# A change to a kernel

A Trainium2 kernel in raw Bass. Each change is traced through the code before it is run; then its result is given, and at the end why.

## The inputs

From the reference program:

~~~python
kernel_name = 'mk_metaformer_d1_conv_nchw256_r2_3d605d'
~~~

The reference program's inputs, by name, type and shape:

~~~text
x: float32 [16, 128, 32, 32]
L0_conv_m1_Win: float32 [2048, 1024]
L0_conv_m1_convw: float32 [1024, 1, 4]
L0_conv_m1_convb: float32 [1024]
L0_conv_m1_Wx: float32 [68, 1024]
L0_conv_m1_Wdt: float32 [1024, 64]
L0_conv_m1_bdt: float32 [1024]
L0_conv_m1_Alog: float32 [1024, 2]
L0_conv_m1_D: float32 [1024]
L0_conv_m1_Wout: float32 [1024, 1024]
L0_conv_m2_Win: float32 [2048, 1024]
L0_conv_m2_convw: float32 [1024, 1, 4]
L0_conv_m2_convb: float32 [1024]
L0_conv_m2_Wx: float32 [68, 1024]
L0_conv_m2_Wdt: float32 [1024, 64]
L0_conv_m2_bdt: float32 [1024]
L0_conv_m2_Alog: float32 [1024, 2]
L0_conv_m2_D: float32 [1024]
L0_conv_m2_Wout: float32 [1024, 1024]
L0_conv_ln1_g: float32 [1024]
L0_conv_ln1_b: float32 [1024]
L0_conv_ln2_g: float32 [1024]
L0_conv_ln2_b: float32 [1024]
L0_conv_W_mid: float32 [128, 128]
L0_conv_W_spa: float32 [1024, 1024]
L0_conv_b_spa: float32 [1024]
L0_conv_W_res: float32 [128, 128]
L0_ffn_W_gat: float32 [128, 16]
L0_ffn_att_src: float32 [4, 4]
L0_ffn_att_dst: float32 [4, 4]
L0_ffn_b_gat: float32 [16]
L0_ffn_ln_gamma: float32 [16]
L0_ffn_ln_beta: float32 [16]
L0_ffn_W1: float32 [4, 128, 256]
L0_ffn_b1: float32 [4, 256]
L0_ffn_W2: float32 [4, 256, 128]
L0_ffn_b2: float32 [4, 128]
L0_ffn_edge_index: int32 [2, 524288]
~~~

## The kernel

This version passes the check below. Parts that the changes do not touch are left out, as marked.

~~~python
from contextlib import ExitStack
import concourse.bass as bass
from concourse import mybir
ALU = mybir.AluOpType
ACT = mybir.ActivationFunctionType
AX = mybir.AxisListType
F32 = mybir.dt.float32
BF16 = mybir.dt.bfloat16
I32 = mybir.dt.int32
P = 128
LOG_P = 7
B, C, S = 16, 128, 1024
NT = B * C
KC = S // P
DTR, NST, DCONV = 64, 2, 4
XD = DTR + 2 * NST
QW = 512
NQ = NT // QW
HALF = S // QW
# ... lines 20 to 23 left out
HEADS, EXP = 4, 4
H16 = HEADS * EXP
# ... lines 26 to 40 left out
ROW = H16 + 2 * HEADS
TR = 256
SUMS = HEADS * (EXP + 1)
class Chain:
    def __init__(self, eng, sem, base=0):
        self.eng, self.sem, self.base, self.n = eng, sem, base, 0
    def mark(self, ins):
        self.n += 1
        ins.then_inc(self.sem, 1)
        return self.n
    def wait(self, mark):
        self.eng.wait_ge(self.sem, self.base + mark)
    def __call__(self, ins, wait_apart=None):
        self.n += 1
        ins.then_inc(self.sem, 1)
        if wait_apart:
            wait_apart(self.eng, (self.sem, self.base + self.n))
        else:
            self.eng.wait_ge(self.sem, self.base + self.n)
    def end(self, per):
        assert self.n == per, (self.n, per)
# ... lines 62 to 91 left out
WIN, WOUT = 3, 4
PAIRS = 16
NQ_ALL = B * S // QW
SLOTS = 7
# ... lines 96 to 99 left out
def sort_places(plan):
    stages, groups = {}, {}
    tick, turn, last = 0, 0, None
    def place(n):
        return (n // PRE_TICKS - B, n % PRE_TICKS) if n < B * PRE_TICKS else divmod(n - B * PRE_TICKS, TICKS)
    for n, (kind, _, _) in enumerate(plan):
        if kind == TURN:
            t, q = last
            first = PACKETS * (t + 1) + TURN_LAG[min(q, TICKS - 1)]
            for g in range(KF // QW):
                groups[divmod(first + g, PACKETS)] = (turn, g)
            turn += 1
            tick = B * PRE_TICKS + TICKS * (t + 2) + (1 if q >= TICKS - 1 else 0)
        elif kind == FLIP:
            stages.setdefault(last, []).append(n)
        else:
            last = place(tick)
            stages.setdefault(last, []).append(n)
            tick += 1
    return stages, groups
def unit_chunks(t, y):
    s, d = divmod(t - OUT_AT, KC)
    at = UNITS * d + UNITS // 3 * y
    return [4 * KC * s + u for u in range(at, at + UNITS // 3) if u < 4 * KC and 0 <= s < NI]
# ... lines 124 to 132 stand in the diff
            return (where or ctx).enter_context(nc.psum_tensor(name, shape, dt))
        sorted_d, first_d, len_d, sums_d, r_d, sz_d, xt_d, v_d, tab_d = (
            scr[k] for k in ("sorted", "first", "len", "sums", "r", "sz", "xt", "v", "tab"))
        s_passed = sem("s_passed")
        def wait_apart(eng, *waits):
            for sem_, n in waits:
                eng.wait_ge(sem_, n)
            eng.sem_inc(s_passed, 1)
        ident = sb("ident", [P, P], F32)
        eps5 = sb("eps5", [P, 1], F32)
        eps6 = sb("eps6", [P, 1], F32)
# ... lines 144 to 147 left out
        x_in = a["x"].rearrange("b c h w -> b c (h w)")
        plan = sort_plan()
        stages, groups = sort_places(plan)
        turns = [n for n, step in enumerate(plan) if step[0] == TURN]
        done_at = [0]
        for kind, _, _ in plan:
            done_at.append(done_at[-1] + {UP: 4, BOTH: 4, FLIP: 2, TURN: 0}[kind])
        def keys_in(n):
            return sum(1 for kind, _, _ in plan[:n] if kind != FLIP) % 2
        def half_done(n, half):
            kind, s, _ = plan[n - 1]
            return done_at[n - 1] + (done_at[n] - done_at[n - 1]) // 2 * (half + 1) if s == LOG_F - 1 else done_at[n]
        with ExitStack() as st, nc.Block() as block:
            w = [{k: a[f"m{m}_{k}"] for k in ("WinT", "convw", "convb", "WxT", "WdtT", "bdt", "Alog", "D", "WoutT")}
# ... lines 162 to 165 left out
            w_in = sb("w_in", [P, WIN, KC, P], F32, st)
            w_out = sb("w_out", [P, WOUT, S], F32, st)
# ... lines 168 to 172 left out
            area = sb("area", [P, 5, S], F32, st)
# ... lines 174 to 187 left out
            stats = sb("stats", [P, HALF, 6], F32, st)
# ... lines 189 to 203 left out
            in_ps = ps("in_ps", [P, 2, QW], F32, st)
            dt_ps = ps("dt_ps", [P, QW], F32, st)
            turn_ps = ps("turn_ps", [P, QW], F32, st)
            out_ps = ps("out_ps", [P, 4, QW], F32, st)
            relu, soft, dec0, dec1, dtu = ([temps[:, i, x, :] for x in range(2)] for i in range(5))
            w_res = bc[:, 0, 0:P]
            b_spa = temps[0:1, 0].rearrange("p x n -> p (x n)")
            w_spa = act[:, 0:2].rearrange("p x k n -> p (x k n)").rearrange("p (k n) -> p k n", n=S)
            xin = [area[:, n, :] for n in (0, 1)]
            r1 = area[:, 2, :]
            r2 = [area[:, n, :] for n in (3, 4)]
            ln_g, ln_b, sn = (area[:, n, :] for n in range(3))
            xo = [area[:, n, :] for n in (3, 4)]
            raw = [act[:, 2].rearrange("p k n -> p (k n)").bitcast(I32),
# ... lines 218 to 278 stand in the diff
                return per * s + (1 if jj == 0 else 1 + 2 * NST + jj) if b is None else per * s + (2 + b if b >= 0 else 0)
            def layer(s):
                return s // NQ
            ends = [image_end(n) for n in range(2 * B)]
            firsts_at = {(e, (1, 2, 4, 2)[n % 4]): n for n, e in enumerate(ends)}
            roots_at = {(e + (n % 4 == 2), (1, 2, 0, 2)[n % 4]): n for n, e in enumerate(ends)}
            seconds_at = {(e + (n % 4 > 0), (3, 0, 2, 0)[n % 4]): n for n, e in enumerate(ends)}
            mids_at = {(e + 1 + (n % 4 == 2), (3, 6, 3, 6)[n % 4]): n for n, e in enumerate(ends[:B])}
            outs_at = {e + 1 + (n % 4 == 2): n for n, e in enumerate(ends)}
            rests_at = {e - (n % 4 != 2): n for n, e in enumerate(ends) if n >= B}
            search = KC * (NI - 1) + KC + 2
# ... lines 290 to 296 left out
            @block.sync
            def _(sp):
                def load_in(n):
                    if n < 2 * NJ:
                        j, z = divmod(n, 2)
                        if n >= WIN:
                            was_j, was_z = divmod(n - WIN, 2)
                            sp.wait_ge((s_mx, s_mz)[was_z], was_j + 1)
                        at = (j % KC) * P + z * S
                        sp.dma_start(w_in[:, n % WIN], w[layer(j // KC)]["WinT"].rearrange("(k p) n -> p k n", p=P)
                                     [:, :, at:at + P]).then_inc(s_win[n % WIN], 16)
                def load_out(c):
                    if c < KC * 2 * B:
                        if c >= WOUT:
                            sp.wait_ge(s_oc, c - WOUT + 1)
                        k = c % KC
                        sp.dma_start(w_out[:, c % WOUT], w[c // (KC * B)]["WoutT"][k * P:(k + 1) * P, :])\
                            .then_inc(s_wout[c % WOUT], 16)
                def load_dt(j):
                    if 0 <= j < NJ:
                        if j >= 2:
                            sp.wait_ge(s_dtm, dt_use(j - 2) + 1)
                        at = (j % KC) * P
                        sp.dma_start(w_dt[:, j % 2], w[layer(j // KC)]["WdtT"][:, at:at + P]).then_inc(s_wdt[j % 2], 16)
                def load_x(m):
                    sp.dma_start(w_x[:], w[m]["WxT"].rearrange("(k p) n -> p k n", p=P)).then_inc(s_wx, 16)
                def load_ln(m):
                    for to, name in ((ln_g, "g"), (ln_b, "b")):
                        sp.dma_start(to, a[f"ln{m + 1}_{name}"].rearrange("(o n) -> o n", o=1).partition_broadcast(P)
                                     .rearrange("p o n -> p (o n)")).then_inc(s_gb, 16)
                def load_xt(s):
                    sp.dma_start(xT[:, s % 2], xt_d[s]).then_inc(s_xt[s % 2], 16)
                def load_image(b):
                    if b < B:
                        if b >= 2:
                            sp.wait_ge(s_pt, b - 1)
                        sp.dma_start(xin[b % 2], x_in[b]).then_inc(s_px[b % 2], 16)
                load_image(0)
                load_image(1)
                for n in range(2):
                    sp.dma_start(raw[n], a["edges"][n].rearrange("(p c) -> p c", p=P)).then_inc(s_edges, 16)
                sp.dma_start(w_spa, a["w_spaT"].rearrange("(k p) n -> p k n", p=P)).then_inc(s_pw, 16)
                sp.dma_start(b_spa, a["b_spa"].rearrange("(o n) -> o n", o=1)).then_inc(s_pw, 16)
                sp.dma_start(w_res, a["w_resT"]).then_inc(s_pw, 16)
                sp.dma_start(w_mid[:], a["w_midT"]).then_inc(s_pw, 16)
                load_x(0)
                for m in range(2):
                    with nc.allow_non_contiguous_dma(reason="small parameters, one to a partition"):
                        for to, of in ((conv_w[:, m], w[m]["convw"].rearrange("(k p) o t -> p k (o t)", p=P)),
# ... lines 346 to 349 left out
                            sp.dma_start(to, of).then_inc(s_small, 16)
# ... lines 351 to 356 left out
                for b in range(B):
                    load_image(b + 2)
                    if b % 4 == 3:
                        sp.wait_ge(s_xs, b + 1)
                        sp.dma_start(xt_d[b // 4], xT[:, b // 4 % 2]).then_inc(s_xst[b // 4 % 2], 16)
                    if b:
                        sp.wait_ge(s_r2, b)
                        sp.dma_start(r_d[b - 1], r2[(b - 1) % 2]).then_inc(s_rst[(b - 1) % 2], 16)
                for x in range(2):
                    sp.wait_ge(s_xst[x], 32)
                    sp.wait_ge(s_pa, B)
                    load_xt(x)
                sp.wait_ge(s_r2, B)
                sp.dma_start(r_d[B - 1], r2[(B - 1) % 2]).then_inc(s_rst[(B - 1) % 2], 16)
                for x in range(2):
                    sp.wait_ge(s_rst[x], 16 * B // 2)
                load_ln(0)
                sorted_out = False
                for t in range(STEPS):
# ... lines 376 to 379 left out
                    if 1 <= t <= NJ:
                        j = t - 1
                        sp.wait_ge(s_ez, j + 1)
                        sp.dma_start(sz_d[j], zst[:, j % 2, :]).then_inc(s_zs[j % 2], 16)
# ... lines 384 to 386 left out
                    if 0 <= j < NJ:
                        if j >= 2:
                            sp.wait_ge(s_y, j - 1)
                        sp.wait_ge(s_zs[j % 2], 16 * (j // 2 + 1))
                        sp.dma_start(gz[:, j % 2, :], sz_d[j]).then_inc(s_gz[j % 2], 16)
                    if t % KC == 0 and 2 <= t // KC + 1 < NQ:
                        s = t // KC + 1
                        sp.wait_ge(s_mz, KC * (s - 1))
                        load_xt(s)
                    if t % KC == 2 and NQ <= t // KC + 1 < NI:
                        s = t // KC + 1
                        sp.wait_ge(s_mz, KC * (s - 1))
                        for x in range(2):
                            sp.wait_ge(s_xos[x], 16 * 2 * (s - NQ + 1))
                        load_xt(s)
                    if t == KC * NQ + 1:
                        sp.wait_ge(s_dtm, dt_use(KC * (NQ - 1), -1) + 1)
                        load_x(1)
                    n = outs_at.get(t - 1)
                    if n is not None and n < B:
                        sp.wait_ge(s_xo, n + 1)
                        sp.dma_start(xt_d[NQ + n // 4].rearrange("p k (i c) -> p i k c", i=4)[:, n % 4],
                                     xo[n % 2].rearrange("p (k c) -> p k c", k=KC)).then_inc(s_xos[n % 2], 16)
                        if n == B - 1:
                            sp.wait_ge(s_sn, B)
                            load_ln(1)
                    elif n is not None:
                        sp.wait_ge(s_v, n - B + 1)
                        sp.dma_start(v_d[n - B], xo[n % 2]).then_inc(s_vst[n % 2], 16)
                    n = rests_at.get(t)
                    if n is not None:
                        i = n - B
                        if i >= 2:
                            sp.wait_ge(s_vst[n % 2], 16 * (i // 2))
                        else:
                            sp.wait_ge(s_xos[n % 2], 16 * B // 2)
                        sp.dma_start(xo[n % 2], r_d[i]).then_inc(s_rx[n % 2], 16)
# ... lines 424 to 426 left out
                    if t == search - 1:
                        sp.wait_ge(s_const, 3)
                        sp.dma_start(sorted_d[NE:NE + P, :].rearrange("(o c) x -> o (c x)", o=1),
                                     pad).then_inc(s_stored, 16)
                        sp.wait_ge(s_cmp, done_at[-1])
                        last = keys[keys_in(len(plan))]
                        sp.dma_start(sorted_d[0:NE, :].rearrange("(p c) o -> p (c o)", p=P),
                                     last[:].bitcast(I32)).then_inc(s_stored, 16)
                        with nc.allow_non_contiguous_dma(reason="one key of a row"):
                            sp.dma_start(first_d[:, :], last[:, 0:1]).then_inc(s_first, 16)
                        sp.wait_ge(s_first, 16)
                        sp.wait_ge(s_mz, NJ)
                        sp.dma_start(firsts, first_d[:, :].rearrange("p o -> o p").partition_broadcast(P)
                                     .rearrange("p o n -> p (o n)")).then_inc(s_first, 16)
                    if t == search + 3:
                        sp.wait_ge(s_len, 1)
                        with nc.allow_non_contiguous_dma(reason="one length of a row"):
                            sp.dma_start(len_d[:, :], len_f[:]).then_inc(s_lend, 16)
# ... lines 445 to 450 left out
            def _(g):
                g.memset(ident[:], 0.0).then_inc(s_const, 1)
                g.memset(eps5[:], 1e-5)
                g.memset(eps6[:], 1e-6)
                for x in range(2):
                    g.memset(padded[x][:], 0.0)
                g.iota(part_i[:], pattern=[[0, 1]], base=0, channel_multiplier=1)
                g.wait_ge(s_const, 1)
                g.affine_select(out=ident[:], in_=ident[:], compare_op=ALU.not_equal, fill=1.0, base=0,
                                pattern=[[-1, P]], channel_multiplier=1).then_inc(s_const, 1)
                g.wait_ge(s_mz, NJ)
                g.memset(pad, NO_KEY).then_inc(s_const, 1)
                g.wait_ge(s_rowi, 1)
                g.wait_ge(s_stored, 32)
                for x in range(2):
                    g.indirect_dma_start(row_of[x].bitcast(I32), None,
                                         sorted_d[0:NE, :].rearrange("(r c) o -> r (c o)", c=KF),
                                         bass.IndirectOffsetOnAxis(ap=row_i[:, x:x + 1], axis=0)).then_inc(s_rows, 16)
                g.wait_ge(s_rows, 32)
            @block.tensor
            def _(t_):
                def turn(place):
                    if place in groups:
                        n, g = groups[place]
                        old = keys[keys_in(turns[n])]
                        t_.wait_ge(s_cmp, half_done(turns[n], g // (GB // 2)))
                        t_.wait_ge(s_tev, n * GB + g)
                        for k in range(QW // P):
                            last = t_.transpose(turn_ps[:, k * P:(k + 1) * P],
                                                old[:, g * QW + k * P:g * QW + (k + 1) * P], ident[:])
                        last.then_inc(s_turn, 1)
# ... lines 482 to 601 left out
            def _(s_):
# ... lines 603 to 610 left out
                def normalise(b):
                    if b < B:
                        s_.wait_ge(s_pd, 2 * b + 1)
                        s_.activation(dev8[:], mv8[:, :, 1], ACT.Sqrt, bias=eps6[:, 0:1]).then_inc(s_pn, 1)
                        s_.wait_ge(s_pd, 2 * b + 2)
                        if b % 4 == 0 and b >= 2 * 4:
                            s_.wait_ge(s_xst[b // 4 % 2], 16 * (b // 8))
                        if b == 4:
                            s_.wait_ge(s_keys, 1)
                        if b >= 8:
                            s_.wait_ge(s_pm, b - 7)
                        for k in range(KC):
                            last = s_.activation(xT[:, b // 4 % 2, k, (b % 4) * P:(b % 4 + 1) * P],
                                                 out_ps[:, k // 4, (k % 4) * P:(k % 4 + 1) * P], ACT.Identity,
                                                 bias=shift8[:, k:k + 1], scale=rstd8[:, k:k + 1])
                        last.then_inc(s_xs, 1)
                def evacuate(j):
# ... lines 628 to 636 left out
                    s_.activation(act[:, s % 3, jj, :], src, ACT.Identity, bias=conv_b[:, m, jj:jj + 1],
                                  scale=conv_w[:, m, jj, 3:4]).then_inc(s_ex, 1)
# ... lines 639 to 646 left out
                def softplus(j):
                    x, m, jj = j % 2, layer(j // KC), j % KC
                    bias = dt_b[:, m, jj:jj + 1]
# ... lines 650 to 748 left out
            def _(v):
                ck = Chain(v, s_ck)
                kc, ks, kl, kb = (Chain(v, x) for x in (s_pck, s_cch, s_lch, s_bch))
                def statistics(b):
                    if b < B:
                        v.wait_ge(s_pt, b + 1)
                        for k in range(KC):
                            op = v.bn_stats(stats8[:, k, :], out_ps[:, k // 4, (k % 4) * P:(k % 4 + 1) * P])
                        kc(op)
                        v.wait_ge(s_xs, b)
                        for k in range(KC):
                            op = v.bn_aggr(mv8[:, k, :], stats8[:, k, :])
                        op.then_inc(s_pd, 1)
                        v.wait_ge(s_pd, 2 * b + 1)
                        v.wait_ge(s_pn, b + 1)
                        kc(v.reciprocal(rstd8[:], dev8[:]))
                        v.scalar_tensor_tensor(out=shift8[:], in0=mv8[:, :, 0], scalar=-1.0, in1=rstd8[:],
                                               op0=ALU.mult, op1=ALU.mult).then_inc(s_pd, 1)
# ... lines 767 to 773 left out
                def sort_stage(n):
                    kind, s, b = plan[n]
                    x = keys_in(n)
                    for half in range(2):
# ... lines 778 to 785 left out
                        else:
                            part = keys[x][:, half * KF // 2:(half + 1) * KF // 2]
                            v.tensor_scalar(part, part, sign[:, b:b + 1], None, ALU.mult).then_inc(s_cmp, 1)
# ... lines 789 to 791 left out
                def conv(j):
                    if j < NJ:
                        x, s, jj = j % 2, j // KC, j % KC
                        acc = act[:, s % 3, jj, :].rearrange("p (b n) -> p b n", n=P)
                        v.wait_ge(s_ex, j + 1)
                        for tap in (2, 1, 0):
# ... lines 798 to 802 left out
                            else:
                                op.then_inc(s_cv, 1)
                def step_size(j):
                    if 0 <= j < NJ:
                        v.wait_ge(s_soft, j + 1)
                        v.tensor_tensor(soft[j % 2], soft[j % 2], relu[j % 2], ALU.add).then_inc(s_dt, 1)
                def scan(j):
                    if 0 <= j < NJ:
# ... lines 811 to 813 left out
                        v.wait_ge(s_dt, j + 1)
                        v.wait_ge(s_u, j + 1)
                        kb(v.tensor_tensor(dtu[x], soft[x], u, ALU.mult))
                        v.wait_ge(s_dte, dt_use(KC * s, 2 * NST - 1) + 1)
                        kb(v.tensor_tensor(h0, dtu[x], bc[:, 0, :], ALU.mult))
                        v.wait_ge(s_dec, j + 1)
# ... lines 820 to 837 left out
                        v.wait_ge(s_gz[x], 16 * (j // 2 + 1))
                        v.tensor_tensor(u, h0, gz[:, x, :], ALU.mult).then_inc(s_y, 1)
                def norm_first(n):
                    v.wait_ge(s_oc, KC * (n + 1))
# ... lines 842 to 844 left out
                    v.bn_aggr(mv[:, n % 2, :], stats[:].rearrange("p h n -> p (h n)")).then_inc(s_ln1, 1)
                    v.wait_ge(s_ln1, n + 1)
                def norm_second(n):
                    v.wait_ge(s_dev, n + 1)
                    kl(v.reciprocal(rstd[:], dev[:, n % 2, :]))
                    if n < B:
                        v.wait_ge(s_mid, n)
                    v.tensor_scalar(sn, out_ps[:, 2 * (n % 2):2 * (n % 2) + 2].rearrange("p h n -> p (h n)"),
                                    mv[:, n % 2, 0:1], rstd[:, 0:1], ALU.subtract, ALU.mult).then_inc(s_ls, 1)
                    v.wait_ge(s_ls, n + 1)
                    v.wait_ge(s_gb, 32 * (n // B + 1))
                    kl(v.tensor_tensor(sn, sn, ln_g, ALU.mult))
                    v.tensor_tensor(sn, sn, ln_b, ALU.add).then_inc(s_sn, 1)
                    v.wait_ge(s_sn, n + 1)
                    if n >= B:
                        v.wait_ge(s_rx[n % 2], 16 * ((n - B) // 2 + 1))
                        v.tensor_tensor(xo[n % 2], xo[n % 2], sn, ALU.add).then_inc(s_rs, 1)
                        v.wait_ge(s_rs, n - B + 1)
# ... lines 863 to 884 left out
                v.wait_ge(s_edges, 32)
# ... lines 886 to 895 left out
                v.tensor_scalar(first, dst_i.bitcast(F32), NO_KEY_F, None, ALU.min).then_inc(s_keys, 1)
                v.wait_ge(s_keys, 1)
# ... lines 898 to 902 left out
                v.wait_ge(s_small, 160)
                v.wait_ge(s_rate, 2)
                bounds = bin_key[:].bitcast(F32)
                for t in range(STEPS):
# ... lines 907 to 917 left out
                    if t == search:
                        v.wait_ge(s_first, 32)
# ... lines 920 to 922 left out
                        ck(v.tensor_reduce(n_rows[:], before, AX.X, ALU.add))
                        ck(v.tensor_scalar(row_f[:], n_rows[:], -1.0, 0.0, ALU.add, ALU.max))
                        v.tensor_copy(row_i[:], row_f[:]).then_inc(s_rowi, 1)
                    if t == search + 2:
                        v.wait_ge(s_rows, 32)
                        v.wait_ge(s_oc, 4 * KC * (NI - 2))
# ... lines 929 to 931 left out
                        for y in range(2):
                            op = v.tensor_reduce(n_in[:, y:y + 1], less[y], AX.X, ALU.add)
                        ck(op)
                        ck(v.scalar_tensor_tensor(out=ends_f[:], in0=row_f[:], scalar=float(KF), in1=n_in[:],
                                                  op0=ALU.mult, op1=ALU.add))
                        ck(v.tensor_copy(row_pos[:], ends_f[:, 0:1]))
                        v.tensor_tensor(len_f[:], ends_f[:, 1:2], ends_f[:, 0:1], ALU.subtract).then_inc(s_len, 1)
                    if t == search + 5:
                        v.wait_ge(s_lend, 32)
                        ck(v.tensor_reduce(len_max[:], len_row, AX.X, ALU.max))
                        ck(v.tensor_scalar(slots_i[:], len_max[:], float(P + 1 + 2 * FR - 1), None, ALU.add))
                        ck(v.tensor_scalar(slots_i[:], slots_i[:], LOG_2FR, None, ALU.logical_shift_right))
                        ck(v.tensor_copy(len_max[:], slots_i[:]))
                        ck(v.tensor_scalar(rounds_i[:], len_max[:], float(PAIRS + 1), float(PAIRS), ALU.max,
                                           ALU.subtract))
        tok_t = sb("tokens", [P, B, S], F32)
        ys = sb("ys", [P, SLOTS, EXP, QW], F32)
# ... lines 949 to 1068 stand in the diff
        s_got = [sem("s_got0"), sem("s_got1")]
        s_mch = sem("s_mch")
        s_fall = sem("s_fall")
        s_fell = sem("s_fell")
        s_w = sem("s_w")
        s_packed = sem("s_packed")
        s_block = sem("s_block")
        s_app = sem("s_app")
        s_reset = sem("s_reset")
        s_free = sem("s_free")
        s_turned = sem("s_turned")
        s_copied = sem("s_copied")
# ... lines 1081 to 1087 left out
        with ExitStack() as st, nc.Block() as block:
# ... lines 1089 to 1107 left out
            got = sb("got", [P, 2, FR, ROW], F32, st)
            by_value = sb("by_value", [P, ROW, FR], F32, st)
            hold0 = sb("hold0", [P, HEADS, F1], F32, st)
            hold1 = sb("hold1", [P, HEADS, F1], F32, st)
            a_dst = sb("a_dst", [P, HEADS, F1], F32, st)
            sink = sb("sink", [P, HEADS, F1], F32, st)
# ... lines 1114 to 1118 left out
            add = sb("add", [P, HEADS, EXP + 1, F1], F32, st)
# ... lines 1120 to 1140 left out
            def _(sp):
                sp.dma_start(w1[:], a["W1"].rearrange("e d f -> d e f")).then_inc(s_mw, 16)
                sp.dma_start(w2[:], a["W2"].rearrange("e (f p) d -> p e f d", p=P)).then_inc(s_mw, 16)
                with nc.allow_non_contiguous_dma(reason="small parameters, one to a partition"):
                    sp.dma_start(b1[:], a["b1"].rearrange("e (f p) -> p e f", p=P)).then_inc(s_mw, 16)
                sp.dma_start(b2[:], a["b2"].rearrange("(o e) d -> o e d", o=1)).then_inc(s_mw, 16)
                for g in range(NQ_ALL - SLOTS):
                    sp.wait_ge(s_yc, EXP * (g + 1))
                    sp.dma_start(y_d[g], ys[:, g % SLOTS].rearrange("p e n -> p (e n)")).then_inc(s_yst[g % SLOTS], 16)
                for n in range(SLOTS):
                    sp.wait_ge(s_yst[n], 16 * len(range(n, NQ_ALL - SLOTS, SLOTS)))
            @block.tensor
            def _(t):
                def hidden(n):
                    if n < NQ_ALL * EXP:
                        g, e = divmod(n, EXP)
                        if n >= 2:
                            t.wait_ge(s_gelu, n - 1)
                        for f in range(FH):
                            last = t.matmul(hid_ps[:, n % 2, f], w1[:, e, f * P:(f + 1) * P],
                                            tokens[:, g * QW:(g + 1) * QW], start=True, stop=True)
                        last.then_inc(s_hid, 1)
                t.wait_ge(s_mw, 64)
                hidden(0)
                for n in range(NQ_ALL * EXP):
                    e = n % EXP
                    hidden(n + 1)
                    if n >= 2:
                        t.wait_ge(s_yc, n - 1)
                    t.matmul(y_ps[:, n % 2], ident[0:1, 0:1].to_broadcast([1, P]),
                             b2[:, e, :].unsqueeze(1).to_broadcast([1, QW // P, P]), start=True, stop=False)
                    t.wait_ge(s_gelu, n + 1)
                    for c in range(QW // P):
                        for f in range(FH):
                            last = t.matmul(y_ps[:, n % 2, c * P:(c + 1) * P], hid[:, n % 2, f, c * P:(c + 1) * P],
                                            w2[:, e, f, :], start=False,
                                            stop=(c == QW // P - 1 and f == FH - 1))
                    last.then_inc(s_yp, 1)
            @block.gpsimd
            def _(g):
# ... lines 1181 to 1198 left out
                def load_keys():
                    g.indirect_dma_start(edge_k[:], None, sorted_d[:, :],
                                         bass.IndirectOffsetOnAxis(ap=key_at[:, 0:1], axis=0)).then_inc(s_key, 16)
# ... lines 1202 to 1206 left out
                def append(y):
                    g.indirect_dma_start(sums_d[:, :], bass.IndirectOffsetOnAxis(ap=out_at[:, y, 0:1], axis=0),
                                         sums[:, y].rearrange("p f x -> p (f x)"), None).then_inc(s_app, 16)
                g.wait_ge(s_reset, 1)
                load_keys()
                def pair():
                    for y in range(2):
                        g.wait_ge(s_idx, 1)
                        g.sem_clear(s_idx)
# ... lines 1216 to 1218 left out
                        g.sem_clear(s_block)
# ... lines 1220 to 1229 left out
            def _(v):
# ... lines 1231 to 1256 left out
                def compute(ck, y):
                    row = by_value[:]
# ... lines 1259 to 1321 left out
            def _(s):
# ... lines 1323 to 1380 left out
        with ExitStack() as st, nc.Block() as block:
# ... lines 1382 to 1407 left out
            def _(sp):
# ... lines 1409 to 1437 left out
            def _(t):
                t.wait_ge(s_nv, 3)
                for e in range(EXP):
                    last = t.transpose(g_ps[:, e, :], by_expert[:, e, :], ident[:])
                last.then_inc(s_gt, 1)
                for q in range(NQ_ALL):
                    if q >= SLOTS:
                        t.wait_ge(s_ring[q % R], 16 * (q // R + (1 if q % R >= SLOTS else 0)))
                    if q >= 2:
                        t.wait_ge(s_fin, q - 1)
                    for c in range(CH):
                        n = CH * q + c
                        t.wait_ge(s_dv, n + 1)
                        t.wait_ge(s_da, n + 1)
                        for e in range(EXP):
                            last = t.matmul(out_ps[:, q % 2, c * P:(c + 1) * P],
                                            rings[q % R][:, e * QW + c * P:e * QW + (c + 1) * P],
                                            diag[:, n % 4, e, :], start=(e == 0), stop=(e == EXP - 1))
                        last.then_inc(s_mix, 1)
            @block.scalar
            def _(s):
                s.wait_ge(s_nv, 1)
                s.activation(vec[1][:], vec[0][:], ACT.Sqrt, bias=eps5[:, 0:1], scale=1.0 / H16).then_inc(s_na, 1)
                s.wait_ge(s_nv, 2)
                s.activation(e_score[:], rank[:], ACT.Exp).then_inc(s_na, 1)
                s.wait_ge(s_gt, 1)
                s.activation(g_tok[:], g_ps[:], ACT.Copy).then_inc(s_gt, 1)
                s.wait_ge(s_gt, 2)
                for q in range(NQ_ALL):
                    for c in range(CH):
                        n = CH * q + c
                        if n >= 4:
                            s.wait_ge(s_mix, n - 3)
                        for e in range(EXP // 2, EXP):
                            j = CH * order[q] + c
                            op = s.activation(diag[:, n % 4, e, :], ident[:], ACT.Copy, scale=g_tok[:, e, j:j + 1])
                        op.then_inc(s_da, 1)
            @block.vector
            def _(v):
# ... lines 1477 to 1574 left out
~~~

## The check

Each version is built for the chip and then run in the instruction-level simulator with its race detector on. The run must end, and the outputs must be finite and agree with the reference within bounds. A version can fail by a data race, a semaphore race, a deadlock, NaN or inf, wrong values, a read of memory that it has not written, or a refusal by the build. The simulator fills memory that was never written with NaN and refuses most reads of bytes that still belong to an earlier tile.

## Change 1, to the kernel above

~~~diff
--- before.py
+++ after.py
@@ -124,9 +124,14 @@
 def program(nc, a, stop=99):
     ctx = ExitStack()
     scr = a["scratch"]
+    first_sems = []
     def sem(name):
         return ctx.enter_context(nc.semaphore(name))
+    def first_sem(name):
+        first_sems.append(stage.enter_context(nc.semaphore(name)))
+        return first_sems[-1]
     with ctx:
+        stage = ctx.enter_context(ExitStack())
         def sb(name, shape, dt, where=None):
             return (where or ctx).enter_context(nc.sbuf_tensor(name, shape, dt))
         def ps(name, shape, dt, where=None):
@@ -218,61 +223,62 @@
                    xT[:, 1].rearrange("p k n -> p (k n)").bitcast(I32)]
             GB = KF // QW
             s_edges, s_keys, s_ck, s_cmp, s_turn, s_tev = (
-                sem(n) for n in ("s_edges", "s_keys", "s_ck", "s_cmp", "s_turn", "s_tev"))
-            s_stored, s_first, s_rowi, s_rows, s_len, s_lend = (
-                sem(n) for n in ("s_stored", "s_first", "s_rowi", "s_rows", "s_len", "s_lend"))
-            s_small = sem("s_small")
-            s_rate = sem("s_rate")
-            s_pw = sem("s_pw")
-            s_px = [sem("s_px0"), sem("s_px1")]
-            s_pt = sem("s_pt")
-            s_pm = sem("s_pm")
-            s_pd = sem("s_pd")
-            s_pn = sem("s_pn")
-            s_xs = sem("s_xs")
-            s_pa = sem("s_pa")
-            s_r1 = sem("s_r1")
-            s_pb = sem("s_pb")
-            s_r2 = sem("s_r2")
-            s_rst = [sem("s_rst0"), sem("s_rst1")]
-            s_xst = [sem("s_xst0"), sem("s_xst1")]
-            s_pck = sem("s_pck")
-            s_win = [sem(f"s_win{n}") for n in range(WIN)]
-            s_wout = [sem(f"s_wout{n}") for n in range(WOUT)]
-            s_xt = [sem("s_xt0"), sem("s_xt1")]
-            s_wx = sem("s_wx")
-            s_wdt = [sem("s_wdt0"), sem("s_wdt1")]
-            s_mx = sem("s_mx")
-            s_mz = sem("s_mz")
-            s_ex = sem("s_ex")
-            s_cch = sem("s_cch")
-            s_cv = sem("s_cv")
-            s_u = sem("s_u")
-            s_ez = sem("s_ez")
-            s_zs = [sem("s_zs0"), sem("s_zs1")]
-            s_gz = [sem("s_gz0"), sem("s_gz1")]
-            s_dtm = sem("s_dtm")
-            s_dte = sem("s_dte")
-            s_ach = sem("s_ach")
-            s_soft = sem("s_soft")
-            s_dt = sem("s_dt")
-            s_dec = sem("s_dec")
-            s_bch = sem("s_bch")
-            s_y = sem("s_y")
-            s_oc = sem("s_oc")
-            s_lch = sem("s_lch")
-            s_ln1 = sem("s_ln1")
-            s_dev = sem("s_dev")
-            s_gb = sem("s_gb")
-            s_ls = sem("s_ls")
-            s_sn = sem("s_sn")
-            s_mid = sem("s_mid")
-            s_xo = sem("s_xo")
-            s_xos = [sem("s_xos0"), sem("s_xos1")]
-            s_rx = [sem("s_rx0"), sem("s_rx1")]
-            s_rs = sem("s_rs")
-            s_v = sem("s_v")
-            s_vst = [sem("s_vst0"), sem("s_vst1")]
+                first_sem(n) for n in ("s_edges", "s_keys", "s_ck", "s_cmp", "s_turn", "s_tev"))
+            s_stored, s_first, s_rowi, s_len, s_lend = (
+                first_sem(n) for n in ("s_stored", "s_first", "s_rowi", "s_len", "s_lend"))
+            s_rows = sem("s_rows")
+            s_small = first_sem("s_small")
+            s_rate = first_sem("s_rate")
+            s_pw = first_sem("s_pw")
+            s_px = [first_sem("s_px0"), first_sem("s_px1")]
+            s_pt = first_sem("s_pt")
+            s_pm = first_sem("s_pm")
+            s_pd = first_sem("s_pd")
+            s_pn = first_sem("s_pn")
+            s_xs = first_sem("s_xs")
+            s_pa = first_sem("s_pa")
+            s_r1 = first_sem("s_r1")
+            s_pb = first_sem("s_pb")
+            s_r2 = first_sem("s_r2")
+            s_rst = [first_sem("s_rst0"), first_sem("s_rst1")]
+            s_xst = [first_sem("s_xst0"), first_sem("s_xst1")]
+            s_pck = first_sem("s_pck")
+            s_win = [first_sem(f"s_win{n}") for n in range(WIN)]
+            s_wout = [first_sem(f"s_wout{n}") for n in range(WOUT)]
+            s_xt = [first_sem("s_xt0"), first_sem("s_xt1")]
+            s_wx = first_sem("s_wx")
+            s_wdt = [first_sem("s_wdt0"), first_sem("s_wdt1")]
+            s_mx = first_sem("s_mx")
+            s_mz = first_sem("s_mz")
+            s_ex = first_sem("s_ex")
+            s_cch = first_sem("s_cch")
+            s_cv = first_sem("s_cv")
+            s_u = first_sem("s_u")
+            s_ez = first_sem("s_ez")
+            s_zs = [first_sem("s_zs0"), first_sem("s_zs1")]
+            s_gz = [first_sem("s_gz0"), first_sem("s_gz1")]
+            s_dtm = first_sem("s_dtm")
+            s_dte = first_sem("s_dte")
+            s_ach = first_sem("s_ach")
+            s_soft = first_sem("s_soft")
+            s_dt = first_sem("s_dt")
+            s_dec = first_sem("s_dec")
+            s_bch = first_sem("s_bch")
+            s_y = first_sem("s_y")
+            s_oc = first_sem("s_oc")
+            s_lch = first_sem("s_lch")
+            s_ln1 = first_sem("s_ln1")
+            s_dev = first_sem("s_dev")
+            s_gb = first_sem("s_gb")
+            s_ls = first_sem("s_ls")
+            s_sn = first_sem("s_sn")
+            s_mid = first_sem("s_mid")
+            s_xo = first_sem("s_xo")
+            s_xos = [first_sem("s_xos0"), first_sem("s_xos1")]
+            s_rx = [first_sem("s_rx0"), first_sem("s_rx1")]
+            s_rs = first_sem("s_rs")
+            s_v = first_sem("s_v")
+            s_vst = [first_sem("s_vst0"), first_sem("s_vst1")]
             def dt_use(j, b=None):
                 s, jj = divmod(j, KC)
                 per = KC + 1 + 2 * NST
@@ -949,120 +955,166 @@
         tokens = tok_t[:].rearrange("p b n -> p (b n)")
         y_d, x2_d = scr["y"], scr["x2"]
         s_tw = sem("s_tw")
-        s_tv = sem("s_tv")
-        s_ta = sem("s_ta")
-        s_tp = sem("s_tp")
-        s_tab = sem("s_tab")
-        s_xv = [sem("s_xv0"), sem("s_xv1")]
-        s_x2 = [sem("s_x20"), sem("s_x21")]
-        s_inv = sem("s_inv")
+        s_wt = sem("s_wt")
+        s_xv = [sem(f"s_xv{n}") for n in range(3)]
+        s_x2 = [sem(f"s_x2{n}") for n in range(3)]
+        s_add = sem("s_add")
+        s_tt = sem("s_tt")
+        s_bn = sem("s_bn")
+        s_st = sem("s_st")
+        s_std = sem("s_std")
+        s_sh = sem("s_sh")
+        s_norm = sem("s_norm")
+        s_bk = sem("s_bk")
+        s_tk = sem("s_tk")
+        s_h = sem("s_h")
+        s_row = sem("s_row")
+        s_tab = [sem("s_tab0"), sem("s_tab1")]
         with ExitStack() as st, nc.Block() as block:
-            stat_ps = ps("stat_ps", [P, 2, HALF, QW], F32, st)
-            h_ps = ps("h_ps", [P, KC, H16], F32, st)
-            tn = sb("tn", [P, S], F32, st)
-            dv = sb("dv", [P, S], F32, st)
+            tok_ps = ps("tok_ps", [P, 2, KC, P], F32, st)
+            chan_ps = ps("chan_ps", [P, KC, P], F32, st)
+            h_banks = ps("h_banks", [P, 2, QW], F32, st)
+            h_ps = h_banks[:, :, 0:KC * ROW].rearrange("p y (k f) -> p y k f", f=ROW)
+            x_v = sb("x_v", [P, 3, S], F32, st)
+            x_raw = sb("x_raw", [P, 3, S], F32, st)
+            x2 = sb("x2", [P, 3, S], F32, st)
+            normed = sb("normed", [P, 2, KC, P], F32, st)
             rows = sb("rows", [P, 2, KC, ROW], F32, st)
-            weighed = sb("weighed", [P, KC, HEADS, EXP], F32, st)
-            weighed2 = sb("weighed2", [P, KC, HEADS, EXP], F32, st)
-            x2 = ys[:, 0].rearrange("p e n -> p (e n)")[:, 0:2 * S].rearrange("p (y n) -> p y n", y=2)
-            x_raw = ys[:, 1].rearrange("p e n -> p (e n)")[:, 0:2 * S].rearrange("p (y n) -> p y n", y=2)
-            inv_c = sb("inv_c", [P, P], F32, st)
-            w_gat = sb("w_gat", [P, H16], F32, st)
-            att_s = sb("att_s", [P, H16], F32, st)
-            att_d = sb("att_d", [P, H16], F32, st)
-            mean_ps, var_ps = (stat_ps[:, i].rearrange("p h n -> p (h n)") for i in range(2))
-            NV, NA, NP = 8, 3, 3
-            full = [P, KC, HEADS, EXP]
+            st8 = sb("st8", [P, KC, 6], F32, st)
+            mean8 = sb("mean8", [P, 2, KC, 2], F32, st)
+            std8 = sb("std8", [P, KC], F32, st)
+            scale8 = sb("scale8", [P, 2, KC], F32, st)
+            bias8 = sb("bias8", [P, 2, KC], F32, st)
+            w_row = sb("w_row", [P, ROW], F32, st)
+            w_att = sb("w_att", [P, 2, HEADS, EXP], F32, st)
+            att = sb("att", [P, 2, H16], F32, st)
             @block.sync
             def _(sp):
-                sp.dma_start(w_gat[:], a["W_gat"]).then_inc(s_tw, 16)
-                for to, name in ((att_s, "att_src"), (att_d, "att_dst")):
-                    sp.dma_start(to[:], a[name].rearrange("(o h) e -> o (h e)", o=1).partition_broadcast(P)
+                def load(b):
+                    if b < B:
+                        if b >= 3:
+                            sp.wait_ge(s_add, b - 2)
+                        for to, of in ((x_v, v_d), (x_raw, x_in)):
+                            sp.dma_start(to[:, b % 3, :], of[b]).then_inc(s_xv[b % 3], 16)
+                def store_rows(b):
+                    sp.wait_ge(s_row, b + 1)
+                    with nc.allow_non_contiguous_dma(reason="a row of the table to a node"):
+                        sp.dma_start(tab_d[b * S:(b + 1) * S, :].rearrange("(t p) f -> p t f", p=P),
+                                     rows[:, b % 2]).then_inc(s_tab[b % 2], 16)
+                load(0)
+                load(1)
+                for used in first_sems:
+                    sp.sem_clear(used)
+                sp.dma_start(w_row[:, 0:H16], a["W_gat"]).then_inc(s_tw, 16)
+                for n, name in enumerate(("att_src", "att_dst")):
+                    sp.dma_start(att[:, n, :], a[name].rearrange("(o h) e -> o (h e)", o=1).partition_broadcast(P)
                                  .rearrange("p o n -> p (o n)")).then_inc(s_tw, 16)
-                def store_rows(bb, y):
-                    sp.wait_ge(s_tv, NV * (2 * bb + y) + NV)
-                    with nc.allow_non_contiguous_dma(reason="a row of the table to a node"):
-                        sp.dma_start(tab_d[bass.ds((2 * bb + y) * S, S), :].rearrange("(t p) f -> p t f", p=P),
-                                     rows[:, y]).then_inc(s_tab, 16)
-                def load_x(b, y):
-                    for to, of in ((x2, v_d), (x_raw, x_in)):
-                        sp.dma_start(to[:, y, :], of[bass.ds(b, 1)].rearrange("o c s -> (o c) s"))\
-                            .then_inc(s_xv[y], 16)
-                def store_x2(b, y):
-                    sp.wait_ge(s_tv, NV * b + 2)
-                    sp.dma_start(x2_d[bass.ds(b, 1)].rearrange("o c s -> (o c) s"), x2[:, y, :]).then_inc(s_x2[y], 16)
-                for y in range(2):
-                    load_x(y, y)
-                with sp.Fori(0, B // 2 - 1) as bb:
-                    for y in range(2):
-                        store_x2(2 * bb + y, y)
-                        sp.wait_ge(s_x2[y], 16 * bb + 16)
-                        load_x(2 * bb + y + 2, y)
-                        store_rows(bb, y)
-                for y in range(2):
-                    store_x2(B - 2 + y, y)
-                    store_rows(B // 2 - 1, y)
-                for y in range(2):
-                    sp.wait_ge(s_x2[y], 16 * B // 2)
-                sp.wait_ge(s_tab, 16 * B)
+                for b in range(B):
+                    load(b + 2)
+                    sp.wait_ge(s_add, b + 1)
+                    sp.dma_start(x2_d[b], x2[:, b % 3, :]).then_inc(s_x2[b % 3], 16)
+                    if b >= 2:
+                        store_rows(b - 2)
+                for b in (B - 2, B - 1):
+                    store_rows(b)
+                for n in range(3):
+                    sp.wait_ge(s_x2[n], 16 * len(range(n, B, 3)))
+                for n in range(2):
+                    sp.wait_ge(s_tab[n], 16 * B // 2)
+            @block.gpsimd
+            def _(g):
+                for b in range(B):
+                    g.wait_ge(s_xv[b % 3], 32 * (b // 3 + 1))
+                    if b >= 3:
+                        g.wait_ge(s_tt, b - 2)
+                        g.wait_ge(s_x2[b % 3], 16 * (b // 3))
+                    g.tensor_tensor(x2[:, b % 3, :], x_v[:, b % 3, :], x_raw[:, b % 3, :], ALU.add).then_inc(s_add, 1)
+            @block.tensor
+            def _(t):
+                def turn(b):
+                    if b < B:
+                        t.wait_ge(s_add, b + 1)
+                        if b >= 2:
+                            t.wait_ge(s_norm, b - 1)
+                        for k in range(KC):
+                            last = t.transpose(tok_ps[:, b % 2, k, :], x2[:, b % 3, k * P:(k + 1) * P], ident[:])
+                        last.then_inc(s_tt, 1)
+                def project(b):
+                    if b >= 0:
+                        t.wait_ge(s_tk, b + 1)
+                        if b >= 2:
+                            t.wait_ge(s_row, b - 1)
+                        for k in range(KC):
+                            last = t.matmul(h_ps[:, b % 2, k, :], tok_t[:, b, k * P:(k + 1) * P], w_row[:],
+                                            start=True, stop=True)
+                        last.then_inc(s_h, 1)
+                turn(0)
+                t.wait_ge(s_wt, 1)
+                for b in range(B):
+                    turn(b + 1)
+                    t.wait_ge(s_norm, b + 1)
+                    t.wait_ge(s_tk, b)
+                    for k in range(KC):
+                        last = t.transpose(chan_ps[:, k, :], normed[:, b % 2, k, :], ident[:])
+                    last.then_inc(s_bk, 1)
+                    project(b - 1)
+                project(B - 1)
             @block.vector
             def _(v):
-                v.memset(inv_c[:], 1.0 / C).then_inc(s_inv, 1)
+                ck = Chain(v, s_bn)
+                def statistics(b):
+                    if b < B:
+                        v.wait_ge(s_tt, b + 1)
+                        for k in range(KC):
+                            op = v.bn_stats(st8[:, k, :], tok_ps[:, b % 2, k, :])
+                        ck(op)
+                        for k in range(KC):
+                            op = v.bn_aggr(mean8[:, b % 2, k, :], st8[:, k, :])
+                        op.then_inc(s_st, 1)
+                        v.wait_ge(s_st, b + 1)
+                        v.wait_ge(s_std, b + 1)
+                        if b >= 2:
+                            v.wait_ge(s_norm, b - 1)
+                        ck(v.reciprocal(scale8[:, b % 2, :], std8[:]))
+                        v.scalar_tensor_tensor(out=bias8[:, b % 2, :], in0=mean8[:, b % 2, :, 0], scalar=-1.0,
+                                               in1=scale8[:, b % 2, :], op0=ALU.mult, op1=ALU.mult).then_inc(s_sh, 1)
+                def table(b):
+                    if b >= 0:
+                        v.wait_ge(s_h, b + 1)
+                        if b >= 2:
+                            v.wait_ge(s_tab[b % 2], 16 * (b // 2))
+                        v.tensor_copy(rows[:, b % 2], h_ps[:, b % 2]).then_inc(s_row, 1)
                 v.wait_ge(s_tw, 48)
-                with v.Fori(0, B // 2) as bb:
-                    for y in range(2):
-                        b = 2 * bb + y
-                        ck = Chain(v, s_tv, NV * b)
-                        wait_apart(v, (s_xv[y], 32 * bb + 32))
-                        ck(v.tensor_tensor(x2[:, y, :], x2[:, y, :], x_raw[:, y, :], ALU.add))
-                        v.wait_ge(s_tp, NP * b + 1)
-                        v.wait_ge(s_ta, NA * b)
-                        ck(v.tensor_tensor(tn[:], x2[:, y, :], mean_ps, ALU.subtract))
-                        v.wait_ge(s_ta, NA * b + 2)
-                        ck(v.reciprocal(dv[:], dv[:]))
-                        ck(v.tensor_tensor(tn[:], tn[:], dv[:], ALU.mult))
-                        v.wait_ge(s_tp, NP * b + 3)
-                        wait_apart(v, (s_tab, 16 * (b - y)))
-                        h_view = rows[:, y, :, 0:H16].rearrange("p t (h e) -> p t h e", e=EXP)
-                        ck(v.tensor_copy(rows[:, y, :, 0:H16], h_ps[:]))
-                        for att, prod_ in ((att_s, weighed), (att_d, weighed2)):
-                            op = v.tensor_tensor(prod_[:], h_view, att[:].rearrange("p (h e) -> p h e", e=EXP)
-                                                 .unsqueeze(1).to_broadcast(full), ALU.mult)
-                        ck(op)
-                        ck(v.tensor_reduce(rows[:, y, :, H16:H16 + HEADS], weighed[:], AX.X, ALU.add))
-                        ck(v.tensor_reduce(rows[:, y, :, H16 + HEADS:ROW], weighed2[:], AX.X, ALU.add))
-                        ck.end(NV)
+                for n in range(2):
+                    op = v.tensor_tensor(w_att[:, n].rearrange("p h e -> p (h e)"), w_row[:, 0:H16], att[:, n, :], ALU.mult)
+                ck(op)
+                v.tensor_reduce(w_row[:, H16:ROW].rearrange("p (n h) -> p n h", n=2), w_att[:], AX.X,
+                                ALU.add).then_inc(s_wt, 1)
+                statistics(0)
+                for b in range(B):
+                    statistics(b + 1)
+                    table(b - 1)
+                table(B - 1)
             @block.scalar
             def _(s):
-                with s.Fori(0, B) as b:
-                    s.wait_ge(s_tv, NV * b + 2)
-                    s.activation(dv[:], tn[:], ACT.Square).then_inc(s_ta, 1)
-                    s.wait_ge(s_tp, NP * b + 2)
-                    s.wait_ge(s_ta, NA * b + 1)
-                    s.activation(dv[:], var_ps, ACT.Sqrt, bias=eps5[:, 0:1]).then_inc(s_ta, 1)
-                    wait_apart(s, (s_tv, NV * b + 4))
-                    s.activation(tokens[:, bass.ds(b * S, S)], tn[:], ACT.Copy).then_inc(s_ta, 1)
-            @block.tensor
-            def _(t):
-                t.wait_ge(s_tw, 48)
-                t.wait_ge(s_inv, 1)
-                with t.Fori(0, B // 2) as bb:
-                    for y in range(2):
-                        b = 2 * bb + y
-                        t.wait_ge(s_tv, NV * b + 1)
-                        for h in range(HALF):
-                            last = t.matmul(stat_ps[:, 0, h], inv_c[:], x2[:, y, h * QW:(h + 1) * QW],
-                                            start=True, stop=True)
-                        last.then_inc(s_tp, 1)
-                        t.wait_ge(s_ta, NA * b + 1)
-                        for h in range(HALF):
-                            last = t.matmul(stat_ps[:, 1, h], inv_c[:], dv[:, h * QW:(h + 1) * QW],
-                                            start=True, stop=True)
-                        last.then_inc(s_tp, 1)
-                        t.wait_ge(s_tv, NV * b + 4)
+                def normalise(b):
+                    if b < B:
+                        s.wait_ge(s_st, b + 1)
+                        s.wait_ge(s_sh, b)
+                        s.activation(std8[:], mean8[:, b % 2, :, 1], ACT.Sqrt, bias=eps5[:, 0:1]).then_inc(s_std, 1)
+                        s.wait_ge(s_sh, b + 1)
+                        if b >= 2:
+                            s.wait_ge(s_bk, b - 1)
                         for k in range(KC):
-                            last = t.matmul(h_ps[:, k, :], tn[:, k * P:(k + 1) * P], w_gat[:], start=True, stop=True)
-                        last.then_inc(s_tp, 1)
+                            last = s.activation(normed[:, b % 2, k, :], tok_ps[:, b % 2, k, :], ACT.Identity,
+                                                bias=bias8[:, b % 2, k:k + 1], scale=scale8[:, b % 2, k:k + 1])
+                        last.then_inc(s_norm, 1)
+                normalise(0)
+                for b in range(B):
+                    s.wait_ge(s_bk, b + 1)
+                    s.activation(tok_t[:, b, :], chan_ps[:].rearrange("p k n -> p (k n)"), ACT.Copy).then_inc(s_tk, 1)
+                    normalise(b + 1)
+        stage.close()
         s_gc = sem("s_gc")
         s_key = sem("s_key")
         s_idx = sem("s_idx")
~~~

### Trace

1. Hunks in order.
   - Hunk 1 adds `first_sems`, `first_sem` and an inner `stage = ctx.enter_context(ExitStack())`.
   - Hunk 2 moves every block-1 semaphore in view to `first_sem`, except `s_rows`, which stays on `sem`.
   - Hunk 3 rewrites the second block. It adds PSUM `tok_ps`, `chan_ps`, `h_banks`; SBUF `x_v`, `x_raw`, `x2` (three slots each), `normed`, `st8`, `mean8`, `std8`, `scale8`, `bias8`, `w_row`, `w_att`, `att`; and new semaphores. The `Fori` loops become Python loops, Pool does the add, `sp` clears the first semaphores, and `stage.close()` follows the block.

2. Scoping. `first_sem` reads `stage` as a closure variable, and `stage` is assigned before the first call. The lists such as `s_px` append one by one, so `first_sems` is flat and `sp.sem_clear(used)` receives single semaphores.

3. Can a clear meet a live wait or increment? The clears stand in block 2, while the first-stage waits and increments stand in block 1, behind that block's end.
   - DMA increments in view have full waits: `s_small` 160, `s_first` 32, `s_lend` 32, `s_edges` 32, `s_stored` 32, `s_rst` 16*B//2.
   - The closing waits for `s_vst` would fall in lines left out (445 to 450).
   - New semaphores of block 2 are allocated while `stage` is open, so none shares a number with a cleared one. Those of block 3 come after `stage.close()`, behind the end of block 2.
   - Whether a later left-out line uses a first-stage semaphore cannot be seen. None of the printed later lines does.

4. PSUM space. `tok_ps` is 2*8*128*4 = 8192 bytes, four banks; `chan_ps` is 4096, two banks; `h_banks` is 4096, two banks. The sum is 16384, exactly the eight banks. The block-1 tensors also sum to 2+1+1+4 = 8 banks and live in their own `st`, so no persistent PSUM tensor can exist beside them. Each `h_ps` half uses 8*24 = 192 columns of a 512-column bank, so no matmul crosses a bank.

5. SBUF. With `rows`, the additions are 3*12 KiB plus 8 KiB for `normed` plus about 2.5 KiB. Beside `tok_t` (64 KiB) and `ys` (56 KiB) this is near 167 KiB, plus outer tensors partly unseen. That is well below about 208 KiB unless the unseen ones are large.

6. Loads and adds. Image 0: two DMAs raise `s_xv[0]` to 32, and Pool waits `32 * (0 // 3 + 1)` = 32. Image 3: `load(3)` waits `s_add` >= 1, so slot 0's inputs are consumed; Pool then waits 64, `s_tt` >= 1 (transpose of image 0 done) and `s_x2[0]` >= 16 (its store landed). Image 15: slot 0, `s_xv` 192, `s_tt` 13, `s_x2[0]` 80, i.e. stores 0,3,6,9,12. Final waits are 96, 80, 80. Could two loads on one semaphore mix? A slot's next load follows an add that had the full count, so no. The Pool operands are all SBUF, which the engine may use.

7. `tok_ps`. `turn(b)` waits `s_add` >= b+1 and, from b=2, `s_norm` >= b-1, so ScalarE has finished image b-2. VectorE's `bn_stats` of b-2 precede that through `s_st`. VectorE reads image b first; ScalarE's Identity reads wait `s_sh` >= b+1, after `bn_stats` completed. Then `statistics(b+1)` touches the other two banks. The Trainium skill's PSUM page says even two engines' reads on one bank and quadrant collide; here they are kept apart.

8. Statistics buffers.
   - `st8`: `ck(op)` waits before `bn_aggr`, and the next `bn_stats` follows `v.wait_ge(s_st, b + 1)`.
   - `std8`: the Sqrt of b waits `s_sh` >= b, after the previous reciprocal.
   - `scale8` and `bias8` at b%2: from b=2 the reciprocal waits `s_norm` >= b-1, so image b-2 has used them.
   - `mean8` at b%2: is its reader of image b-2 finished when `bn_aggr` of b writes? `statistics(b-1)` waited `s_std` >= b, and that Sqrt came after `s_sh` >= b-1. Both readers are finished.
   - `scalar_tensor_tensor` reads `scale8` after the `ck` wait on the reciprocal.

9. `normed`, `chan_ps`, tokens. ScalarE writes `normed` slot b%2 after `s_bk` >= b-1, so the transposes of b-2 are done. PE writes `chan_ps` after `s_norm` >= b+1 and `s_tk` >= b; ScalarE copies it after `s_bk` >= b+1. `tok_t[:, b, :]` covers the same columns as the old `bass.ds(b * S, S)`.

10. Projection and table. `project(b)` waits `s_tk` >= b+1 and from b=2 `s_row` >= b-1, so its bank has been copied. Its eight start matmuls share a bank; each `start=True` clears bits only, and each column group is one complete matmul, so no sum is lost. `w_row` columns 0 to 15 come by DMA under `s_tw` 48; columns 16 to 23 by the reduce, counted in `s_wt`. PE waits `s_wt`, which comes after the DMA wait and both writes, so no unwritten column is read. VectorE's `table(b)` writes `rows[b % 2]` after `s_tab[b % 2]` >= 16*(b//2), e.g. b=2 needs 16 from store 0. Final count is 128 on each.

11. Values. Formerly the mean and variance came from a 1/C matmul over channels. Now tokens lie on partitions and the 128 channels are the free axis; x*rstd - mean*rstd is the same normalisation with eps5 inside the root. The attention score sum over e of h*att equals x times the sum over e of W*att, which is `w_row[:, H16:ROW]`. Its view (n h) puts source heads at 16 to 19 and destination heads at 20 to 23, as before.

12. Is there a cycle? PE: `turn(0)`, `s_wt`, `turn(1)`, waits `s_norm` 1. VectorE issues `s_wt` before `statistics(0)`, which needs `s_tt` 1 and `s_std` 1, and ScalarE gives the latter from `s_st` 1. `statistics(1)` needs `s_std` 2; ScalarE must first see `s_bk` 1, which PE gives after `s_norm` 1 alone. For b=1 PE gives `s_bk` 2 and `project(0)`; VectorE's `statistics(2)` needs `s_std` 3, from ScalarE after `s_bk` 2, then `table(0)` takes `s_h` 1. In the middle, `project(2)` at PE trip 3 needs `s_row` 1 from VectorE's trip 1. At the end, `turn(16)`, `statistics(16)` and `normalise(16)` are skipped; `project(15)` needs `s_row` 14 and `table(15)` needs `s_tab[1]` 112, from store 13, issued by `sp` at trip 15. `sp` at trip b waits `s_add` b+1, then `s_row` b-1; Pool runs ahead on stores already issued. No cycle appears.

13. Forecast. No fault was found in the second block. The riskiest new access is clearing and reusing the first-stage semaphores, closed by the block ends on both sides, with `stage.close()` standing after the clearing block; unseen later uses or name clashes remain. The riskiest data access, rewriting `tok_ps`, is closed by `t.wait_ge(s_norm, b - 1)`. A pass is expected.

Verdict before the run: it passes the check (chance of passing: 77 in 100).

### Result

The version passed the check. It also gave the right result on a Trainium2 chip.

## Why change 1 passed

A near version failed with a data race:

~~~text
PsumBankConflict: PSUM bank conflict (core 0): PE WRITE(h_ps) and the earlier DVE READ(h_ps) both use PSUM bank 6, partitions 0-31, and nothing orders them: the earlier instruction is DVE instruction #2430 and engine PE is only synchronized with DVE instructions through #2429.
Prior Instruction I-12665 : DVE TensorCopy wait:S[s_h]>=1 out=[dt.float32@rows_set:[[384, 128], [1, 192]]] in=[dt.float32@h_ps_set:[[384, 128], [1, 192]]]  update:S[s_row]++1
[cut]
~~~

From that version to this one:

~~~diff
--- before.py
+++ after.py
@@ -974,5 +974,6 @@
             tok_ps = ps("tok_ps", [P, 2, KC, P], F32, st)
             chan_ps = ps("chan_ps", [P, KC, P], F32, st)
-            h_ps = ps("h_ps", [P, 2, KC, ROW], F32, st)
+            h_banks = ps("h_banks", [P, 2, QW], F32, st)
+            h_ps = h_banks[:, :, 0:KC * ROW].rearrange("p y (k f) -> p y k f", f=ROW)
             x_v = sb("x_v", [P, 3, S], F32, st)
             x_raw = sb("x_raw", [P, 3, S], F32, st)
~~~

The easiest place to break was the projection's PSUM. `h_banks = ps("h_banks", [P, 2, QW], F32, st)` gives each parity its own bank of 512 fp32, and `h_ps` is a view of the first `KC * ROW` = 192 columns of each. For VectorE's copies PE's `project(b)` waits only `t.wait_ge(s_row, b - 1)`, and that only from b = 2, so it may write image b while VectorE still copies image b-1 from the other half. That is safe only because the halves lie in different banks.

In the near version `h_ps` was `[P, 2, KC, ROW]`: 2*192 = 384 columns, 1536 bytes, inside one 2 KiB bank. Its message shows this: row step 384 on `h_ps_set`, a 192-column DVE TensorCopy read waiting `S[s_h]>=1` and updating `s_row`, and a PE write in the same bank 6, partitions 0-31, with PE synchronised only through the DVE instruction before it. The columns are probably disjoint (image 0 read, image 1 written); the bank is shared. The rule is in the PSUM skill page and the message alike: two engines on one bank and quadrant need an order, whatever the address.

The semaphore reuse rests on the clears in the second block and on `stage.close()` after that block.

The trace in hindsight. The forecast was right. Step 4 with step 10 decides it: each `h_ps` half has 192 columns of its own bank, and PE waits `s_row` >= b-1 "so its bank has been copied". Step 4 does not say that PE and VectorE overlap across the halves, which is why separate banks are needed.

Step 12's "`sp` at trip b waits `s_add` b+1, then `s_row` b-1" is loose: the `s_row` wait stands only at trips b >= 2, and the argument does not depend on the first two trips.

Step 3 rested on left-out lines 445 to 450 and later blocks; step 5's total rested on unseen outer tensors. The pass settles both for the simulator, the space and the late uses, and the chip run gave right results.

To carry over. When a PSUM tensor is double-buffered between TensorE and VectorE, compute the bytes of each half: halves smaller than 2 KiB can share a bank, so a wait that frees only one half leaves a bank conflict.
